# A change to a kernel

A Trainium2 kernel in Tile for eight cores. Each change is traced through the code before it is run; then its result is given, and at the end why.

## The inputs

From the reference program:

~~~python
kernel_name = 'mk_xattn_ffn_d2_seqx_r8_ca89b7'
~~~

The reference program's inputs, by name, type and shape, before any split over the cores:

~~~text
x: bfloat16 [64, 128, 128]
fside_BxSxS_0: bfloat16 [64, 128, 128]
ctx_1024: bfloat16 [64, 120, 128]
L0_xattn_Wq: bfloat16 [128, 128]
L0_xattn_bq: bfloat16 [128]
L0_xattn_Wk: bfloat16 [128, 128]
L0_xattn_bk: bfloat16 [128]
L0_xattn_Wv: bfloat16 [128, 128]
L0_xattn_bv: bfloat16 [128]
L0_xattn_Wp: bfloat16 [128, 128]
L0_xattn_bp: bfloat16 [128]
L0_ffn_wqkv: bfloat16 [24, 128]
L0_ffn_w1: bfloat16 [8, 704, 128]
L0_ffn_w2: bfloat16 [8, 128, 352]
L1_xattn_W_q: bfloat16 [128, 128]
L1_xattn_b_q: bfloat16 [128]
L1_xattn_W_k: bfloat16 [128, 128]
L1_xattn_b_k: bfloat16 [128]
L1_xattn_W_v: bfloat16 [128, 128]
L1_xattn_b_v: bfloat16 [128]
L1_xattn_W_o: bfloat16 [128, 128]
L1_xattn_b_o: bfloat16 [128]
L1_ffn_Wg: bfloat16 [8, 128]
L1_ffn_bg: bfloat16 [8]
L1_ffn_W1: bfloat16 [8, 64, 128]
L1_ffn_W2: bfloat16 [8, 128, 64]
~~~

## The kernel

This version passes the check below.

~~~python
from concourse import mybir
F32 = mybir.dt.float32
BF = mybir.dt.bfloat16
F16 = mybir.dt.float16
FR = mybir.dt.float32r
ACT = mybir.ActivationFunctionType
ALU = mybir.AluOpType
AX = mybir.AxisListType
EP = mybir.EngineType
NB = 8
S = 128
D = 128
SM = 120
H = 16
E0 = 8
F0 = 352
CAP = 64
SPIN = 368
EPS = 1e-5
SC = 8 ** -0.5
SHIFT = 6.0
FCH = [(0, 128), (128, 128), (224, 128)]
def input_shard_spec():
    b = (("core_a", "core_b", "hbm"), None, None)
    return {"x": b, "fside_BxSxS_0": b, "ctx_1024": b}
def kernel(tc, ins, outs):
    nc = tc.nc
    V, A, G, T, SY = nc.vector, nc.scalar, nc.gpsimd, nc.tensor, nc.sync
    out = outs[0]
    with (
        tc.sbuf_pool(name="cst", bufs=1) as cp,
        tc.sbuf_pool(name="wk", bufs=2) as wp,
        tc.psum_pool(name="pS", bufs=2) as pS,
        tc.psum_pool(name="pO", bufs=2) as pO,
        tc.psum_pool(name="pM", bufs=2) as pM,
    ):
        xin = [cp.tile([S, 4, D], BF, name="xin%d" % h) for h in range(2)]
        cxi = cp.tile([SM, NB, D], BF, name="cxi")
        wq = cp.tile([D, D], BF, name="wq")
        wk = cp.tile([D, D], BF, name="wk")
        wv = cp.tile([D, D], BF, name="wv")
        wpj = cp.tile([D, D], BF, name="wpj")
        brows = cp.tile([128, D], BF, name="brows")
        wrt = cp.tile([32, D], BF, name="wrt")
        fsT = cp.tile([D, NB, S], BF, name="fsT")
        cxT = cp.tile([D, NB, SM], BF, name="cxT")
        w1T = cp.tile([D, E0, 2 * F0], BF, name="w1T")
        w2T = cp.tile([128, 3, E0, D], BF, name="w2T")
        be = cp.tile([2, D], BF, name="be")
        warm1 = cp.tile([128, 1], F32, name="warm1")
        l1T = cp.tile([D, 4, D], BF, name="l1T")
        u1T = cp.tile([D, 4, 128], BF, name="u1T")
        u2T = cp.tile([128, 4, D], BF, name="u2T")
        junk = cp.tile([128, 512], BF, name="junk")
        V.memset(junk[:], 0.0)
        V.memset(brows[:], 0.0)
        V.memset(warm1[:], 0.0)
        A.activation(warm1[:], warm1[:], ACT.Exp)
        def row(eng, i, n, w=D, dst=brows):
            eng.dma_start(out=dst[i:i + 1, 0:w], in_=ins[n][:].rearrange("(o d) -> o d", o=1))
        def tload(dst, src):
            SY.dma_start_transpose(out=dst, in_=src)
        SY.dma_start(out=xin[0][:, 0, :], in_=ins["x"][0, :, :])
        SY.dma_start(out=xin[0][:, 1:4, :], in_=ins["x"][1:4, :, :].rearrange("b p d -> p b d"))
        A.dma_start(out=wk[:], in_=ins["L0_xattn_Wk"][:, :])
        A.dma_start(out=wq[:], in_=ins["L0_xattn_Wq"][:, :])
        row(A, 0, "L0_xattn_bq", dst=be)
        row(A, 1, "L0_xattn_bk", dst=be)
        tload(fsT[:].rearrange("d b q -> d (b q)"), ins["fside_BxSxS_0"][:, :, :].rearrange("b p d -> (b p) d"))
        A.dma_start(out=wv[:], in_=ins["L0_xattn_Wv"][:, :])
        tload(cxT[:].rearrange("d b q -> d (b q)"), ins["ctx_1024"][:, :, :].rearrange("b p d -> (b p) d"))
        SY.dma_start(out=cxi[:], in_=ins["ctx_1024"][:, :, :].rearrange("b p d -> p b d"))
        row(SY, 2, "L0_xattn_bv")
        SY.dma_start(out=wpj[:], in_=ins["L0_xattn_Wp"][:, :])
        row(SY, 3, "L0_xattn_bp")
        SY.dma_start(out=xin[1][:], in_=ins["x"][4:8, :, :].rearrange("b p d -> p b d"))
        SY.dma_start(out=wrt[0:24, :], in_=ins["L0_ffn_wqkv"][:, :])
        SY.dma_start(out=wrt[24:32, :], in_=ins["L1_ffn_Wg"][:, :])
        for i, n in ((4, "L1_xattn_b_q"), (5, "L1_xattn_b_k"), (6, "L1_xattn_b_v"), (7, "L1_xattn_b_o")):
            row(SY, i, n)
        row(SY, 8, "L1_ffn_bg", 8)
        for i, n in enumerate(["W_k", "W_v", "W_q", "W_o"]):
            tload(l1T[:, (1, 2, 0, 3)[i], :], ins["L1_xattn_" + n][:, :])
        tload(w1T[:].rearrange("d e f -> d (e f)"), ins["L0_ffn_w1"][:, :, :].rearrange("e f d -> (e f) d"))
        for c, (f0, fn) in enumerate(FCH):
            tload(w2T[:fn, c, :, :].rearrange("f e h -> f (e h)"), ins["L0_ffn_w2"][:, :, f0:f0 + fn].rearrange("e h f -> (e h) f"))
        tload(u1T[:].rearrange("d c r -> d (c r)"), ins["L1_ffn_W1"][:, :, :].rearrange("e r d -> (e r) d"))
        u2i = cp.tile([D, E0, 64], BF, name="u2i")
        SY.dma_start(out=u2i[:], in_=ins["L1_ffn_W2"][:, :, :].rearrange("e d r -> d e r"))
        ident = cp.tile([128, 128], BF, name="ident")
        identf = cp.tile([128, 128], F32, name="identf")
        mhalf = cp.tile([128, 4], F32, name="mhalf")
        G.memset(identf[:], 1.0)
        G.affine_select(out=identf[:], in_=identf[:], pattern=[[-1, 128]], compare_op=ALU.is_equal, fill=0.0, base=0, channel_multiplier=1)
        V.memset(mhalf[:], -0.5)
        hmg = cp.tile([128, 4, 4], F32, name="hmg")
        G.memset(hmg[:], 1.0)
        G.affine_select(out=hmg[:], in_=hmg[:], pattern=[[-8, 4], [-32, 4]], compare_op=ALU.is_ge, fill=0.0, base=0, channel_multiplier=1)
        G.affine_select(out=hmg[:], in_=hmg[:], pattern=[[8, 4], [32, 4]], compare_op=ALU.is_ge, fill=0.0, base=7, channel_multiplier=-1)
        V.tensor_copy(ident[:], identf[:])
        hm = cp.tile([128, 4], F32, name="hm")
        V.tensor_reduce(hm[:], hmg[:], axis=AX.X, op=ALU.add)
        vf = cp.tile([S, NB, H, 9], F16, name="vf")
        vc = cp.tile([SM, NB, H, 9], F16, name="vc")
        v1 = cp.tile([SM, NB, H, 9], BF, name="v1")
        wq32 = cp.tile([D, D], F32, name="wq32")
        wp32 = cp.tile([D, D], F32, name="wp32")
        V.tensor_copy(wq32[:], wq[:])
        warm = pS.tile([128, 2, 512], F32, name="S")
        def spin(n):
            for k in range(n):
                T.matmul(warm[:, k % 2, :], lhsT=junk[:, 0:128], rhs=junk[:], start=True, stop=True)
        def tpose(dst, srcs, evac=None, rows=128, cols=128, dt=BF):
            n = len(srcs)
            pt = pM.tile([128, n, 128], dt, name="M")
            idn = ident if dt == BF else identf
            for i, s in enumerate(srcs):
                p = s.shape[0]
                T.transpose(pt[:s.shape[1], i, :p], s, idn[:p, :p])
            (evac or V.tensor_copy)(dst, pt[:rows, :, :cols])
        def ln_norm(src, xn, i0, i1, pool=0):
            n = i1 - i0
            st = wp.tile([128, n, 6], F32, name="st%d" % n)
            mv = wp.tile([128, n, 2], F32, name="mv%d" % n)
            for i in range(n):
                V.bn_stats(st[:, i, :], src[:, i0 + i, :])
            for i in range(n):
                V.bn_aggr(mv[:, i, :], st[:, i, :])
            rs = wp.tile([128, n], F32, name="rs%d" % n)
            nm = wp.tile([128, n], F32, name="nm%d" % n)
            e = G if pool else V
            e.tensor_scalar(rs[:], mv[:, :, 1], EPS, None, op0=ALU.add)
            G.tensor_tensor(rs[:], rs[:], mhalf[:, :n], op=ALU.pow)
            if pool:
                G.tensor_tensor(nm[:], mv[:, :, 0], rs[:], op=ALU.mult)
                G.tensor_scalar(nm[:], nm[:], -1.0, None, op0=ALU.mult)
            else:
                V.scalar_tensor_tensor(nm[:], in0=mv[:, :, 0], scalar=-1.0, in1=rs[:], op0=ALU.mult, op1=ALU.mult)
            for i in range(n):
                e.tensor_scalar(xn[:, i0 + i, :], src[:, i0 + i, :], rs[:, i:i + 1], nm[:, i:i + 1], op0=ALU.mult, op1=ALU.add)
        def make_q(xnT, w, bi, dt, nm, i, pool=False):
            qp = pM.tile([128, 1, S], F32, name="M")
            T.matmul(qp[:, 0, :], lhsT=w, rhs=xnT[:, i, :], start=True, stop=True)
            qb = wp.tile([128, 4, S], dt, name="qb" + nm, tag="qb", bufs=5)
            mb = hm[:].rearrange("p (j o) -> p j o", o=1).to_broadcast([128, 4, S])
            if pool:
                qs = wp.tile([128, 1, S], F32, name="qs")
                if nm == "1":
                    A.activation(qs[:], qp[:], ACT.Identity, bias=bcol[:, bi:bi + 1])
                else:
                    V.tensor_scalar(qs[:], qp[:], bcol[:, bi:bi + 1], None, op0=ALU.add)
                G.tensor_tensor(qb[:], qs[:].to_broadcast([128, 4, S]), mb, op=ALU.mult)
            else:
                V.scalar_tensor_tensor(qb[:], in0=qp[:].to_broadcast([128, 4, S]), scalar=bcol[:, bi:bi + 1], in1=mb, op0=ALU.add, op1=ALU.mult)
            return qb
        def bias_mm(o, i, n, stop=False, start=False, rep=1):
            r = brows[:, :n] if rep == 1 else brows[:, :n].rearrange("p (o n) -> p o n", o=1).to_broadcast([128, rep, n])
            T.matmul(o, lhsT=ident[:, i:i + 1].to_broadcast([128, o.shape[0]]), rhs=r, start=start, stop=stop, skip_group_check=True)
        def v_proj(dst, xT, n, w, bi, hf):
            vp = pM.tile([128, 4, D], F32, name="M")
            bias_mm(vp[:n], bi, D, start=True, rep=4)
            for i in range(4):
                T.matmul(vp[:n, i, :], lhsT=xT[:, 4 * hf + i, :], rhs=w, start=False, stop=True, skip_group_check=True)
            V.tensor_copy(dst[:, 4 * hf:4 * hf + 4, :, 0:8], vp[:n].rearrange("p b (h e) -> p b h e", e=8))
        xr = [cp.tile([S, 4, D], F32, name="xr%d" % h) for h in range(2)]
        xo = [cp.tile([S, 2, D], BF, name="xo%d" % q) for q in range(4)]
        gd = cp.tile([128, 320], BF, name="gd")
        ones = cp.tile([128, 1], BF, name="ones")
        V.memset(ones[:], 1.0)
        flag = cp.tile([1, 1], mybir.dt.int32, name="flag")
        rds = [cp.tile([128, NB, H], F32, name="rd%d" % l) for l in range(2)]
        qbs, pts, ops, ob = {}, {}, {}, [None]
        def score(l, b, k):
            kT, kn, va = KT[l][k // 2]
            if k % 2 == 0:
                pts[l, b, k // 2] = wp.tile([128, H, S], BF if l else F16, name="P%d%d" % (k // 2, l), tag="P%d" % (k // 2))
            P, qb, gg = pts[l, b, k // 2], qbs[l, b], k % 2
            sp = pS.tile([128, 2, 512], F32, name="S")
            for g2 in range(2):
                g = 2 * gg + g2
                T.matmul(sp[:kn, g2, :], lhsT=kT[32 * g:32 * g + 32, b, :], rhs=qb[32 * g:32 * g + 32, :, :].rearrange("p j q -> p (j q)"), start=True, stop=True)
            A.activation(P[:kn, 8 * gg:8 * gg + 8, :].rearrange("p h q -> p (h q)"), sp[:kn, :, :].rearrange("p g n -> p (g n)"), ACT.Exp, scale=SC, bias=0.0 if l else -SHIFT)
        def score_max(l, b):
            kts, qb = KT[l], qbs[l, b]
            for ti in range(len(kts)):
                pts[l, b, ti] = wp.tile([128, H, S], BF if l else F16, name="P%d%d" % (ti, l), tag="P%d" % ti)
            for g in range(4):
                sp = pS.tile([128, 2, 512], F32, name="S")
                s4 = sp[:].rearrange("p t (j k) -> p t j k", j=4)
                mx = wp.tile([128, 2, 4], F32, name="mx")
                for ti, (kT, kn, va) in enumerate(kts):
                    for j in range(4):
                        T.matmul(s4[:, ti, j, :kn], lhsT=qb[32 * g:32 * g + 32, j, :], rhs=kT[32 * g:32 * g + 32, b, :], start=True, stop=True)
                    V.tensor_reduce(mx[:, ti, :], s4[:, ti, :, :kn], axis=AX.X, op=ALU.max)
                if len(kts) == 2:
                    V.tensor_tensor(mx[:, 0, :], mx[:, 0, :], mx[:, 1, :], op=ALU.max)
                u = wp.tile([128, 2, 4, 128], F32, name="u", bufs=1)
                for ti, (kT, kn, va) in enumerate(kts):
                    V.tensor_tensor(u[:, ti, :, :kn], s4[:, ti, :, :kn], mx[:, 0, :].rearrange("p (j o) -> p j o", o=1).to_broadcast([128, 4, kn]), op=ALU.subtract)
                    A.activation(u[:, ti, :, :kn], u[:, ti, :, :kn], ACT.Exp, scale=SC)
                    tpose(pts[l, b, ti][:kn, 4 * g:4 * g + 4, :], [u[:, ti, j, :kn] for j in range(4)], rows=kn, dt=F32)
        def check(l, b0, b1, eng):
            lo, hi = (1e-30, 1e30) if l else (1.0 / 60000.0, 32.0)
            r = rds[l][:, b0:b1, :].rearrange("p b h -> p (b h)")
            n = 16 * (b1 - b0)
            ge, le = wp.tile([128, n], BF, name="ge%d" % n), wp.tile([128, n], BF, name="le%d" % n)
            eng.tensor_scalar(ge[:], r, lo, None, op0=ALU.is_ge)
            eng.tensor_scalar(le[:], r, hi, None, op0=ALU.is_le)
            eng.tensor_tensor(gd[:, 128 * l + 16 * b0:128 * l + 16 * b1], ge[:], le[:], op=ALU.mult)
        def pv(l, b, ti, h0, h1):
            if ti == 0 and h0 == 0 and l:
                ob[0] = pO.tile([128, 512], F32, name="O")
            if ti == 0 and h0 == 0:
                ops[l, b] = ob[0][:, 0:9 * H].rearrange("p (h e) -> p h e", e=9)
            kT, kn, va = KT[l][ti]
            for h in range(h0, h1):
                T.matmul(ops[l, b][:, h, :], lhsT=pts[l, b, ti][:kn, h, :], rhs=va[:kn, b, h, :], start=ti == 0 and h == 0, stop=ti == len(KT[l]) - 1, skip_group_check=True)
        def norm(l, b):
            op, rd = ops[l, b], rds[l][:, b, :]
            V.reciprocal(rd, op[:, :, 8])
            on = wp.tile([128, H, 8], BF if l else F32, name="on%d" % l)
            V.tensor_tensor(on[:], op[:, :, 0:8], rd.rearrange("p (h o) -> p h o", o=1).to_broadcast([128, H, 8]), op=ALU.mult)
            ops[l, b] = on
        def turn(l, b):
            dt = BF if l else F32
            oT = wp.tile([128, 1, 128], dt, name="oT%d" % l)
            tpose(oT[:], [ops[l, b][:].rearrange("p h e -> p (h e)")], dt=dt)
            ops[l, b] = oT
        def proj(l, b):
            hf, i = b // 4, b % 4
            res = xr[hf] if l else xin[hf]
            yp = pM.tile([128, D], F32, name="M")
            bias_mm(yp[:], 7 if l else 3, D, start=True)
            T.matmul(yp[:], lhsT=ops[l, b][:, 0, :], rhs=l1T[:, 3, :] if l else wp32[:], start=False, stop=True, skip_group_check=True)
            V.tensor_tensor(xr[hf][:, i, :], yp[:], res[:, i, :], op=ALU.add)
        def ln_pair(q, dt, pool=0):
            xn = wp.tile([128, 2, D], dt, name="xn" if dt == BF else "xnf")
            ln_norm(xr[q // 2][:, 2 * (q % 2):2 * (q % 2) + 2, :], xn, 0, 2, pool)
            return xn
        def turn_pair(xn, dt):
            xnT = wp.tile([D, 2, S], dt, name="xnT" if dt == BF else "xnTf")
            tpose(xnT[:], [xn[:, i, :] for i in range(2)], dt=dt)
            return xnT
        def top2(lg):
            m8 = wp.tile([128, 2, 8], F32, name="m8")
            for i in range(2):
                V.max(m8[:, i, :], lg[:, i, :])
            t = wp.tile([128, 2, 2], F32, name="gt2")
            V.tensor_tensor(t[:, :, 0], m8[:, :, 0], m8[:, :, 1], op=ALU.subtract)
            A.activation(t[:, :, 0], t[:, :, 0], ACT.Tanh, scale=0.5)
            V.tensor_scalar(t[:, :, 1], t[:, :, 0], -0.5, 0.5, op0=ALU.mult, op1=ALU.add)
            mk = wp.tile([128, 2, 8], BF, name="mk")
            V.tensor_tensor(mk[:], lg[:], m8[:, :, 1:2].to_broadcast([128, 2, 8]), op=ALU.is_ge)
            g = wp.tile([128, 2, 8], F32, name="g")
            V.tensor_tensor(g[:], lg[:], m8[:, :, 0:1].to_broadcast([128, 2, 8]), op=ALU.is_ge)
            V.tensor_tensor(g[:], g[:], t[:, :, 0:1].to_broadcast([128, 2, 8]), op=ALU.mult)
            V.tensor_tensor(g[:], g[:], t[:, :, 1:2].to_broadcast([128, 2, 8]), op=ALU.add)
            gb = wp.tile([128, 2, 8], BF, name="gb")
            V.tensor_tensor(gb[:], g[:], mk[:], op=ALU.mult)
            return mk, gb
        def router(xnT, tanh_exp):
            rp = pM.tile([128, 2, 24], F32, name="M")
            for i in range(2):
                T.matmul(rp[:, i, :], lhsT=xnT[:, i, :], rhs=wrT32[:], start=True, stop=True)
            r = wp.tile([128, 2, 24], F32, name="r")
            V.tensor_copy(r[:], rp[:])
            p = wp.tile([128, 2, 8, 8], F32, name="rp")
            V.tensor_tensor(p[:], r[:, :, 0:8].rearrange("p b (e o) -> p b e o", o=1).to_broadcast([128, 2, 8, 8]),
                            r[:, :, 8:16].rearrange("p b (o j) -> p b o j", o=1).to_broadcast([128, 2, 8, 8]), op=ALU.mult)
            m = wp.tile([128, 2, 8], F32, name="rm")
            V.tensor_reduce(m[:], p[:], axis=AX.X, op=ALU.max)
            V.tensor_tensor(p[:], p[:], m[:].rearrange("p b (e o) -> p b e o", o=1).to_broadcast([128, 2, 8, 8]), op=ALU.subtract)
            pf = p[:].rearrange("p b e j -> p (b e j)")
            if tanh_exp:
                A.activation(pf, pf, ACT.Tanh, scale=0.5)
                u = wp.tile([128, 128], F32, name="rq")
                V.tensor_scalar(u[:], pf, -1.0, 1.0, op0=ALU.mult, op1=ALU.add)
                V.reciprocal(u[:], u[:])
                V.scalar_tensor_tensor(pf, in0=pf, scalar=1.0, in1=u[:], op0=ALU.add, op1=ALU.mult)
            else:
                A.activation(pf, pf, ACT.Exp)
            z = wp.tile([128, 2, 8], F32, name="rs2")
            V.tensor_reduce(z[:], p[:], axis=AX.X, op=ALU.add)
            V.tensor_tensor(p[:], p[:], r[:, :, 16:24].rearrange("p b (o j) -> p b o j", o=1).to_broadcast([128, 2, 8, 8]), op=ALU.mult)
            n = wp.tile([128, 2, 8], F32, name="rn")
            V.tensor_reduce(n[:], p[:], axis=AX.X, op=ALU.add)
            V.reciprocal(z[:], z[:])
            V.tensor_tensor(n[:], n[:], z[:], op=ALU.mult)
            return top2(n)
        xgs, ogTs, hss = {}, {}, {}
        def dispatch(q, tanh_exp, pool, actcopy, late=0):
            hf, o, c = q // 2 + 2 * late, 2 * (q % 2), {}
            if q % 2 == 0:
                xgs[hf] = wp.tile([D, E0, 4, CAP], BF, name="xg")
                ogTs[hf] = wp.tile([128, 4, 4, 128], BF, name="ogT")
            def d0():
                c["xn"] = ln_pair(q, F32, pool)
                c["xb"] = wp.tile([128, 2, D], BF, name="xb")
                G.tensor_copy(c["xb"][:], c["xn"][:])
            def d1():
                c["xnT"] = turn_pair(c["xn"], F32)
            def d2():
                c["mk"], c["gb"] = router(c["xnT"], tanh_exp)
            def d3():
                mk = c["mk"][:].rearrange("p b e -> p (b e)")
                rp = pM.tile([128, 16], F32, name="M")
                T.matmul(rp[:], lhsT=tri[:], rhs=mk, start=True, stop=True)
                rk = wp.tile([128, 16], BF, name="rk")
                V.scalar_tensor_tensor(rk[:], in0=mk, scalar=-192.0, in1=rp[:], op0=ALU.mult, op1=ALU.add)
                if late:
                    V.tensor_scalar(rk[:], rk[:], -float(CAP), None, op0=ALU.add)
                else:
                    V.tensor_scalar(gd[:, 256 + 16 * q:272 + 16 * q], rp[:], CAP - 0.5, None, op0=ALU.is_lt)
                oh = c["oh"] = wp.tile([128, CAP, 16], BF, name="oh")
                V.tensor_tensor(oh[:], iot[:], rk[:].rearrange("p (o b) -> p o b", o=1).to_broadcast([128, CAP, 16]), op=ALU.is_equal)
                og = c["og"] = wp.tile([128, CAP, 16], BF, name="og")
                V.tensor_tensor(og[:], oh[:], c["gb"][:].rearrange("p b e -> p (b e)").rearrange("p (o b) -> p o b", o=1).to_broadcast([128, CAP, 16]), op=ALU.mult)
            def d4(i):
                gp = pM.tile([128, E0, CAP], F32, name="M")
                T.matmul(gp[:], lhsT=c["xb"][:, i, :], rhs=c["oh"][:, :, 8 * i:8 * i + 8].rearrange("p s e -> p e s"), start=True, stop=True)
                (A.copy if actcopy else V.tensor_copy)(xgs[hf][:, :, o + i, :], gp[:])
            def d5():
                pt = pM.tile([128, 2, 4, 128], BF, name="M")
                for i in range(2):
                    for pr in range(4):
                        for e2 in range(2):
                            T.transpose(pt[64 * e2:64 * e2 + 64, i, pr, :], c["og"][:, :, 8 * i + 2 * pr + e2], ident[:])
                (A.copy if actcopy else V.tensor_copy)(ogTs[hf][:, o:o + 2], pt[:])
            return [d0, d1, d2, d3, lambda: d4(0), lambda: d4(1), d5]
        hh, hps = {}, {}
        def ex_up(hf, st):
            pr, ci = divmod(st, 3)
            f0, fn = FCH[ci]
            xg = xgs[hf]
            sp = pS.tile([128, 2, 2, 256], F32, name="S")
            for ag in range(2):
                for e2 in range(2):
                    T.matmul(sp[:, ag, e2, :], lhsT=w1T[:, 2 * pr + e2, F0 * ag + f0:F0 * ag + f0 + fn], rhs=xg[:, 2 * pr + e2, :, :].rearrange("d b s -> d (b s)"), start=True, stop=True)
            sl = wp.tile([128, 512], BF, name="sl", bufs=3)
            A.activation(sl[:], sp[:, 0, :, :].rearrange("p e n -> p (e n)"), ACT.Silu)
            h = hh[hf, st] = wp.tile([128, 2, 4, CAP], BF, name="h", bufs=4)
            hv, gv = h[:].rearrange("p e b s -> p (e b s)"), sp[:, 1, :, :].rearrange("p e n -> p (e n)")
            if ci == 1:
                gs = wp.tile([128, 512], BF, name="gs")
                A.copy(gs[:], gv)
                V.tensor_tensor(hv, gs[:], sl[:], op=ALU.mult)
            else:
                V.tensor_tensor(hv, gv, sl[:], op=ALU.mult)
        def ex_down(hf, st):
            pr, ci = divmod(st, 3)
            if st == 0:
                hss[hf] = wp.tile([128, 4, 4, D], BF, name="hs")
            if ci == 0:
                hps[hf] = pO.tile([128, 4, D], F32, name="O")
            hp, h = hps[hf], hh[hf, st]
            for b in range(4):
                for e2 in range(2):
                    T.matmul(hp[64 * e2:64 * e2 + 64, b, :], lhsT=h[:, e2, b, :], rhs=w2T[:, ci, 2 * pr + e2, :], start=(ci == 0 and b == 0), stop=ci == 2, skip_group_check=True)
            if ci == 2:
                A.copy(hss[hf][:, pr], hp[:])
        def ex_join(hf, bs=(0, 1, 2, 3)):
            n = len(bs)
            yp = pM.tile([128, n, D], F32, name="M")
            for b in bs:
                for pr in range(4):
                    T.matmul(yp[:, b - bs[0], :], lhsT=ogTs[hf][:, b, pr, :], rhs=hss[hf][:, pr, b, :], start=pr == 0, stop=pr == 3)
            xv = xr[hf % 2][:, bs[0]:bs[0] + n, :]
            V.tensor_tensor(xv, yp[:], xv, op=ALU.add)
        def ffn1(q):
            hf, o, c = q // 2, 2 * (q % 2), {}
            def f0():
                c["xn"] = ln_pair(q, BF)
                c["xrr"] = wp.tile([128, 2, D], FR, name="xrr")
                A.copy(c["xrr"][:], xr[hf][:, o:o + 2, :])
            def f1():
                c["xnT"] = turn_pair(c["xn"], BF)
            def f2():
                rp = pM.tile([128, 2, 8], F32, name="M")
                for i in range(2):
                    T.matmul(rp[:, i, :], lhsT=c["xnT"][:, i, :], rhs=wrT[:, 0, 24:32], start=True, stop=False, skip_group_check=True)
                    bias_mm(rp[:, i, :], 8, 8, stop=True)
                lg = wp.tile([128, 2, 8], F32, name="lg")
                V.tensor_copy(lg[:], rp[:])
                _, c["gt"] = top2(lg)
            def f3(c2):
                sp = c["sp", c2] = pS.tile([128, 2, 2, 256], F32, name="S")
                for k in range(2):
                    T.matmul(sp[:, 0, k, :], lhsT=u1T[:, 2 * c2 + k, :], rhs=c["xnT"][:].rearrange("d b q -> d (b q)"), start=True, stop=True)
                sl = c["sl", c2] = wp.tile([128, 512], BF, name="sl", bufs=3)
                A.activation(sl[:], sp[:, 0, :, :].rearrange("p k n -> p (k n)"), ACT.Gelu)
            def f4(c2):
                sp = c["sp", c2]
                for k in range(2):
                    for i in range(2):
                        for e2 in range(2):
                            e = 2 * (2 * c2 + k) + e2
                            T.matmul(sp[64 * e2:64 * e2 + 64, 1, k, 128 * i:128 * i + 128], lhsT=c["gt"][:, i, e:e + 1].to_broadcast([128, 64]), rhs=ident[:], start=True, stop=True)
                h = c["h", c2] = wp.tile([128, 2, 256], BF, name="h1", tag="h", bufs=4)
                V.tensor_tensor(h[:].rearrange("p k n -> p (k n)"), sp[:, 1, :, :].rearrange("p k n -> p (k n)"), c["sl", c2][:], op=ALU.mult)
            def f5(c2):
                if c2 == 0:
                    c["acc"] = pO.tile([128, 2, D], F32, name="O")
                    for t in range(2):
                        for i in range(2):
                            T.matmul(c["acc"][:, t, :], lhsT=sel[:, i, t, :], rhs=c["xrr"][:, i, :], start=t == 0 and i == 0, stop=False, skip_group_check=True)
                for k in range(2):
                    for t in range(2):
                        T.matmul(c["acc"][:, t, :], lhsT=c["h", c2][:, k, :].rearrange("p (n t) -> p t n", t=2)[:, t, :], rhs=u2T[:, 2 * c2 + k, :], start=False, stop=(c2 == 1 and k == 1), skip_group_check=True)
            def f6():
                A.copy(xo[q][:], c["acc"][:])
            return dict(f0=f0, f1=f1, f2=f2, f3=f3, f4=f4, f5=f5, f6=f6)
        bcol = cp.tile([128, 32], F32, name="bcol")
        kfT = cp.tile([D, NB, S], FR, name="kfT")
        cxR = cp.tile([D, NB, SM], FR, name="cxR")
        def k_proj(hf):
            kp = pM.tile([128, 512], F32, name="M")
            T.matmul(kp[:], lhsT=wk[:], rhs=fsT[:, 4 * hf:4 * hf + 4, :].rearrange("d b q -> d (b q)"), start=True, stop=True)
            A.activation(kfT[:, 4 * hf:4 * hf + 4, :].rearrange("d b q -> d (b q)"), kp[:], ACT.Identity, bias=bcol[:, 1:2])
        xnA = wp.tile([128, 4, D], F32, name="xnf")
        xnTA = wp.tile([D, 4, S], F32, name="xnTf")
        with tc.manual_schedule(engines={EP.PE, EP.Pool}):
            spin(17)
            ln_norm(xin[0], xnA, 0, 1)
            ln_norm(xin[0], xnA, 1, 4)
            tpose(xnTA[:, 0:1, :], [xnA[:, 0, :]], dt=F32)
            pt = pM.tile([128, 2], BF, name="M")
            T.transpose(pt[:, :], be[:], ident[:2, :2])
            V.tensor_copy(bcol[:, 0:2], pt[:, 0:2])
            spin(3)
            qbs[0, 0] = make_q(xnTA, wq32[:], 0, FR, "0", 0)
            spin(2)
            k_proj(0)
            spin(3)
        A.copy(cxR[:, 0:4], cxT[:, 0:4])
        for t, n in ((vf, S), (vc, SM), (v1, SM)):
            V.memset(t[:n, :, :, 8:9], 1.0)
        for h in range(2):
            G.tensor_copy(vc[:, 4 * h:4 * h + 4, :, 0:8], cxi[:, 4 * h:4 * h + 4, :].rearrange("p b (h e) -> p b h e", e=8))
            if h == 0:
                G.tensor_copy(wp32[:], wpj[:])
        G.tensor_copy(cxR[:, 4:8], cxT[:, 4:8])
        tri = cp.tile([128, 128], BF, name="tri")
        G.memset(tri[:], 1.0)
        G.affine_select(out=tri[:], in_=tri[:], pattern=[[1, 128]], compare_op=ALU.is_gt, fill=0.0, base=0, channel_multiplier=-1)
        self_ = cp.tile([128, 2, 2, 128], F32, name="self_")
        sel = cp.tile([128, 2, 2, 128], FR, name="sel")
        iot_i = cp.tile([128, CAP], mybir.dt.int32, name="iot_i")
        G.iota(iot_i[:], pattern=[[1, CAP]], base=-192, channel_multiplier=0)
        iot = cp.tile([128, CAP, 16], BF, name="iot")
        G.tensor_copy(iot[:], iot_i[:].rearrange("p (s o) -> p s o", o=1).to_broadcast([128, CAP, 16]))
        wrT = cp.tile([D, 1, 32], BF, name="wrT")
        wrT32 = cp.tile([D, 24], F32, name="wrT32")
        k1T = cp.tile([D, NB, SM], BF, name="k1T")
        def k1_proj(hf):
            kp = pM.tile([128, 4 * SM], F32, name="M")
            T.matmul(kp[:], lhsT=l1T[:, 1, :], rhs=cxT[:, 4 * hf:4 * hf + 4, :].rearrange("d b q -> d (b q)"), start=True, stop=True)
            V.tensor_scalar(k1T[:, 4 * hf:4 * hf + 4, :].rearrange("d b q -> d (b q)"), kp[:], bcol[:, 5:6], None, op0=ALU.add)
        def small():
            pt = pM.tile([128, 128], BF, name="M")
            T.transpose(pt[:, :], brows[:], ident[:])
            V.tensor_copy(bcol[:, 2:16], pt[:, 2:16])
            tpose(wrT[:], [wrt[:]], cols=32)
            V.tensor_copy(wrT32[:], wrT[:, 0, 0:24])
        def u2_turn():
            tpose(u2T[:], [u2i[:, 2 * c:2 * c + 2, :].rearrange("d e r -> d (e r)") for c in range(4)], evac=lambda o, i: V.tensor_scalar(o, i, 2.0, None, op0=ALU.mult))
        KT = [[(cxR, SM, vc), (kfT, S, vf)], [(k1T, SM, v1)]]
        xnB = wp.tile([128, 4, D], F32, name="xnf4", tag="xnf4")
        xnTB = wp.tile([D, 4, S], F32, name="xnTf4", tag="xnTf4")
        todo = {}
        def at(t, *fs):
            todo.setdefault(t, []).extend(fs)
        def set_q(l, b, xT, w, bi, dt, nm, i, pool):
            def f():
                qbs[l, b] = make_q(xT, w, bi, dt, nm, i, pool)
            return f
        def run(t):
            for f in todo.pop(t, ()):
                f()
        at(0, lambda: tpose(xnTA[:, 1:4, :], [xnA[:, i, :] for i in range(1, 4)], dt=F32))
        for b in range(1, 4):
            at((1, 3, 5)[b - 1], set_q(0, b, xnTA, wq32[:], 0, FR, "0", b, b > 1))
        at(2, lambda: v_proj(vf, fsT, S, wv[:], 2, 0))
        at(5, lambda: k_proj(1))
        at(8, lambda: ln_norm(xin[1], xnB, 0, 4, 4))
        at(10, lambda: tpose(xnTB[:], [xnB[:, i, :] for i in range(4)], dt=F32))
        at(9, lambda: v_proj(vf, fsT, S, wv[:], 2, 1))
        at(12, small)
        for i in range(4):
            at(13 + 3 * i, set_q(0, 4 + i, xnTB, wq32[:], 0, FR, "0", i, True))
        at(14, lambda: k1_proj(0))
        at(15, lambda: v_proj(v1, cxT, SM, l1T[:, 2, :], 6, 0))
        at(17, lambda: k1_proj(1))
        at(18, lambda: v_proj(v1, cxT, SM, l1T[:, 2, :], 6, 1))
        at(20, u2_turn)
        at(21, lambda: G.memset(w2T[0:32, 2, :, :], 0.0))
        def make_sel():
            G.memset(self_[:], 1.0)
            G.affine_select(out=self_[:], in_=self_[:], pattern=[[128, 2], [-1, 2], [-2, 128]], compare_op=ALU.is_equal, fill=0.0, base=0, channel_multiplier=1)
            G.tensor_copy(sel[:], self_[:])
        at(46, make_sel)
        for b in range(8):
            t = 4 * b
            at(t + 3, lambda b=b: pv(0, b, 0, 0, 16))
            at(t + 4, lambda b=b: pv(0, b, 1, 0, 8))
            at(t + 5, lambda b=b: (pv(0, b, 1, 8, 16), norm(0, b)))
            at(t + 7, lambda b=b: turn(0, b))
            at(t + 8, lambda b=b: proj(0, b))
        ds = [dispatch(q, q >= 2, q < 2, q >= 1) for q in range(4)]
        for q, sl in ((0, (12, 15, 16, 22, 24, 25, 26)), (1, (20, 23, 24, 29, 31, 31, 33)), (2, (28, 31, 32, 37, 39, 39, 40)), (3, (36, 39, 40, 45, 47, 47, 48))):
            for k, t in enumerate(sl):
                at(t, ds[q][k])
        with tc.manual_schedule(engines={EP.PE}):
            for t in range(32):
                score(0, t // 4, t % 4)
                if t % 4 == 2:
                    ob[0] = pO.tile([128, 512], F32, name="O")
                if t > 1:
                    T.matmul(ob[0][:, 512 - SPIN:], lhsT=junk[:, 0:128], rhs=junk[:, 0:SPIN], start=t % 4 == 2, stop=True, skip_group_check=True)
                run(t)
            for t in range(12):
                ex_up(0, t)
                run(32 + t)
                if t > 1:
                    ex_down(0, t - 2)
            ex_down(0, 10)
            run(44)
            ex_down(0, 11)
            def l1_q(q):
                c = {}
                def a():
                    c["xn"] = ln_pair(q, BF)
                def d():
                    c["xnT"] = turn_pair(c["xn"], BF)
                def e(i):
                    qbs[1, 2 * q + i] = make_q(c["xnT"], l1T[:, 0, :], 4, BF, "1", i, q < 2)
                return [a, d, lambda: e(0), lambda: e(1)]
            la, lb, lc, ld = [l1_q(q) for q in range(4)]
            run(45)
            ex_join(0, (0, 1))
            run(46)
            ex_join(0, (2, 3))
            run(47)
            for t, f in ((0, la[0]), (1, lb[0]), (4, la[1]), (6, la[2]), (7, la[3]), (8, lb[1]), (9, lb[2]), (10, lb[3])):
                at(t + 48, f)
            for t in range(12):
                ex_up(1, t)
                run(48 + t)
                if t > 1:
                    ex_down(1, t - 2)
            ex_down(1, 10)
            ex_down(1, 11)
            score(1, 0, 0)
            ex_join(1, (0, 1))
            score(1, 0, 1)
            ex_join(1, (2, 3))
            F = [ffn1(q) for q in range(4)]
            for b in range(8):
                t = 2 * b
                at(t + 103, lambda b=b: (pv(1, b, 0, 0, 16), norm(1, b)))
                at(t + 105, lambda b=b: turn(1, b))
                at(t + 106, lambda b=b: proj(1, b))
            for t, f in ((2, lc[0]), (3, ld[0]), (4, lc[1]), (5, lc[2]), (6, lc[3]), (6, ld[1]), (7, ld[2]), (8, ld[3])):
                at(t + 100, f)
            for q, sl in ((0, (9, 12, 13)), (1, (13, 16, 17)), (2, (17, 20, 21))):
                at(100 + sl[0], F[q]["f0"])
                at(100 + sl[1], F[q]["f1"])
                at(100 + sl[2], F[q]["f2"])
            at(111, lambda: check(0, 0, 8, G))
            at(115, lambda: check(1, 0, 6, G))
            for t in range(2, 16):
                score(1, t // 2, t % 2)
                run(100 + t)
            every = [cp.tile([128, 8, 2 * D], BF, name="every%d" % q) for q in range(4)]
            ov = out[:, :, :].rearrange("(r q b) p d -> q r (b p d)", r=8, q=4)
            def send(q):
                with tc.collective(replica_groups=[list(range(8))], shared_outs=[every[q][:]], sems=1) as cc:
                    (recv,) = cc.sems
                    inc = cc.remote_dma_broadcast_einops(every[q][:], xo[q][:].rearrange("p b d -> p (b d)"), remote_sem=recv, repeat="R p f -> S p R f")
                    cc.wait_inc(recv, inc, acquire=[every[q][:]])
                for r in range(0, 8, 4):
                    SY.dma_start(out=ov[q, r:r + 4].rearrange("r (p x) -> p r x", p=128), in_=every[q][:, r:r + 4, :])
            def fin(f):
                return [lambda: f["f3"](0), lambda: f["f3"](1), lambda: f["f4"](0), lambda: f["f4"](1), lambda: f["f5"](0), lambda: (f["f5"](1), f["f6"]())]
            a0, a1, a2, a3 = [fin(F[q]) for q in range(4)]
            run(116)
            a0[0](), a0[1]()
            run(117)
            a0[2](), a0[3]()
            run(118)
            a1[0](), a0[4](), a1[1](), a0[5]()
            check(1, 6, 8, V)
            fp = pM.tile([1, 320], F32, name="M")
            T.matmul(fp[:], lhsT=ones[:], rhs=gd[:], start=True, stop=True)
            fm = wp.tile([1, 1], F32, name="fm")
            V.tensor_reduce(fm[:], fp[:], axis=AX.X, op=ALU.min)
            V.tensor_scalar(flag[:], fm[:], 127.5, None, op0=ALU.is_lt)
            run(119), run(120)
            a1[2](), a1[3](), a1[4]()
            run(121)
            a1[5](), a2[0](), a2[1]()
            run(122)
            a2[2](), a2[3](), a2[4](), a2[5]()
            assert not todo
            def redo():
                for hf in range(2):
                    xn = wp.tile([128, 4, D], F32, name="xnf4", tag="xnf4")
                    xnT = wp.tile([D, 4, S], F32, name="xnTf4", tag="xnTf4")
                    ln_norm(xin[hf], xn, 0, 4)
                    tpose(xnT[:], [xn[:, i, :] for i in range(4)], dt=F32)
                    for i in range(4):
                        b = 4 * hf + i
                        qbs[0, b] = make_q(xnT, wq32[:], 0, FR, "0", i)
                        score_max(0, b)
                        ob[0] = pO.tile([128, 512], F32, name="O")
                        pv(0, b, 0, 0, 16)
                        pv(0, b, 1, 0, 16)
                        norm(0, b)
                        turn(0, b)
                        proj(0, b)
                    for late in range(2):
                        for q in range(2 * hf, 2 * hf + 2):
                            for f in dispatch(q, False, 0, False, late):
                                f()
                    for k in (hf, hf + 2):
                        for t in range(12):
                            ex_up(k, t)
                            ex_down(k, t)
                        ex_join(k, (0, 1))
                        ex_join(k, (2, 3))
                    for q in range(2 * hf, 2 * hf + 2):
                        for f in l1_q(q):
                            f()
                        for b in (2 * q, 2 * q + 1):
                            score_max(1, b)
                            pv(1, b, 0, 0, 16)
                            norm(1, b)
                            turn(1, b)
                            proj(1, b)
                        if q < 3:
                            f = ffn1(q)
                            f["f0"](), f["f1"](), f["f2"]()
                            for g in fin(f):
                                g()
            bad = nc.values_load(flag[0:1, 0:1], min_val=0, max_val=1, skip_runtime_bounds_check_because="the result of a comparison is 0 or 1")
            with tc.If(bad > 0):
                redo()
            F[3]["f0"]()
            send(0)
            send(1)
            send(2)
            F[3]["f1"]()
            a3[0](), a3[1]()
            F[3]["f2"]()
            a3[2](), a3[3](), a3[4](), a3[5]()
            send(3)
~~~

## The check

Each version is built for the chip and then run in the instruction-level simulator with its race detector on. The run must end, and the outputs must be finite and agree with the reference within bounds. A version can fail by a data race, a semaphore race, a deadlock, NaN or inf, wrong values, a read of memory that it has not written, or a refusal by the build. The simulator fills memory that was never written with NaN and refuses most reads of bytes that still belong to an earlier tile. Tile gives a tile its slot at its first write; tiles of one tag take their slots in the order in which the code first writes them, while other ready work may be reordered; a deadlock over slots is found when the kernel is built.

## Change 1, to the kernel above

~~~diff
--- before.py
+++ after.py
@@ -233,15 +233,17 @@
             bias_mm(yp[:], 7 if l else 3, D, start=True)
             T.matmul(yp[:], lhsT=ops[l, b][:, 0, :], rhs=l1T[:, 3, :] if l else wp32[:], start=False, stop=True, skip_group_check=True)
             V.tensor_tensor(xr[hf][:, i, :], yp[:], res[:, i, :], op=ALU.add)
-        def ln_pair(q, dt, pool=0):
-            xn = wp.tile([128, 2, D], dt, name="xn" if dt == BF else "xnf")
+        def ln_pair(q, dt, pool=0, xn=None):
+            if xn is None:
+                xn = wp.tile([128, 2, D], dt, name="xn" if dt == BF else "xnf")
             ln_norm(xr[q // 2][:, 2 * (q % 2):2 * (q % 2) + 2, :], xn, 0, 2, pool)
             return xn
-        def turn_pair(xn, dt):
-            xnT = wp.tile([D, 2, S], dt, name="xnT" if dt == BF else "xnTf")
+        def turn_pair(xn, dt, xnT=None):
+            if xnT is None:
+                xnT = wp.tile([D, 2, S], dt, name="xnT" if dt == BF else "xnTf")
             tpose(xnT[:], [xn[:, i, :] for i in range(2)], dt=dt)
             return xnT
-        def top2(lg):
+        def top2(lg, gb=None):
             m8 = wp.tile([128, 2, 8], F32, name="m8")
             for i in range(2):
                 V.max(m8[:, i, :], lg[:, i, :])
@@ -255,7 +257,8 @@
             V.tensor_tensor(g[:], lg[:], m8[:, :, 0:1].to_broadcast([128, 2, 8]), op=ALU.is_ge)
             V.tensor_tensor(g[:], g[:], t[:, :, 0:1].to_broadcast([128, 2, 8]), op=ALU.mult)
             V.tensor_tensor(g[:], g[:], t[:, :, 1:2].to_broadcast([128, 2, 8]), op=ALU.add)
-            gb = wp.tile([128, 2, 8], BF, name="gb")
+            if gb is None:
+                gb = wp.tile([128, 2, 8], BF, name="gb")
             V.tensor_tensor(gb[:], g[:], mk[:], op=ALU.mult)
             return mk, gb
         def router(xnT, tanh_exp):
@@ -366,14 +369,16 @@
                     T.matmul(yp[:, b - bs[0], :], lhsT=ogTs[hf][:, b, pr, :], rhs=hss[hf][:, pr, b, :], start=pr == 0, stop=pr == 3)
             xv = xr[hf % 2][:, bs[0]:bs[0] + n, :]
             V.tensor_tensor(xv, yp[:], xv, op=ALU.add)
+        keep = [(cp.tile([128, 2, D], BF, name="kxn%d" % q), cp.tile([D, 2, S], BF, name="kxT%d" % q), cp.tile([128, 2, 8], BF, name="kgt%d" % q), cp.tile([128, 2, D], FR, name="kxr%d" % q)) for q in (2, 3)]
         def ffn1(q):
             hf, o, c = q // 2, 2 * (q % 2), {}
+            kxn, kxT, kgt, kxr = keep[q - 2] if q >= 2 else (None,) * 4
             def f0():
-                c["xn"] = ln_pair(q, BF)
-                c["xrr"] = wp.tile([128, 2, D], FR, name="xrr")
-                A.copy(c["xrr"][:], xr[hf][:, o:o + 2, :])
+                c["xn"] = ln_pair(q, BF, xn=kxn)
+                c["xrr"] = kxr or wp.tile([128, 2, D], FR, name="xrr")
+                G.tensor_copy(c["xrr"][:], xr[hf][:, o:o + 2, :])
             def f1():
-                c["xnT"] = turn_pair(c["xn"], BF)
+                c["xnT"] = turn_pair(c["xn"], BF, kxT)
             def f2():
                 rp = pM.tile([128, 2, 8], F32, name="M")
                 for i in range(2):
@@ -381,7 +386,7 @@
                     bias_mm(rp[:, i, :], 8, 8, stop=True)
                 lg = wp.tile([128, 2, 8], F32, name="lg")
                 V.tensor_copy(lg[:], rp[:])
-                _, c["gt"] = top2(lg)
+                _, c["gt"] = top2(lg, kgt)
             def f3(c2):
                 sp = c["sp", c2] = pS.tile([128, 2, 2, 256], F32, name="S")
                 for k in range(2):
@@ -561,7 +566,7 @@
                 at(t + 106, lambda b=b: proj(1, b))
             for t, f in ((2, lc[0]), (3, ld[0]), (4, lc[1]), (5, lc[2]), (6, lc[3]), (6, ld[1]), (7, ld[2]), (8, ld[3])):
                 at(t + 100, f)
-            for q, sl in ((0, (9, 12, 13)), (1, (13, 16, 17)), (2, (17, 20, 21))):
+            for q, sl in ((0, (9, 12, 13)), (1, (13, 16, 17)), (2, (17, 19, 21))):
                 at(100 + sl[0], F[q]["f0"])
                 at(100 + sl[1], F[q]["f1"])
                 at(100 + sl[2], F[q]["f2"])
@@ -572,34 +577,35 @@
                 run(100 + t)
             every = [cp.tile([128, 8, 2 * D], BF, name="every%d" % q) for q in range(4)]
             ov = out[:, :, :].rearrange("(r q b) p d -> q r (b p d)", r=8, q=4)
-            def send(q):
-                with tc.collective(replica_groups=[list(range(8))], shared_outs=[every[q][:]], sems=1) as cc:
-                    (recv,) = cc.sems
-                    inc = cc.remote_dma_broadcast_einops(every[q][:], xo[q][:].rearrange("p b d -> p (b d)"), remote_sem=recv, repeat="R p f -> S p R f")
-                    cc.wait_inc(recv, inc, acquire=[every[q][:]])
-                for r in range(0, 8, 4):
-                    SY.dma_start(out=ov[q, r:r + 4].rearrange("r (p x) -> p r x", p=128), in_=every[q][:, r:r + 4, :])
+            def send(qs):
+                with tc.collective(replica_groups=[list(range(8))], shared_outs=[every[q][:] for q in qs], sems=len(qs)) as cc:
+                    inc = {}
+                    for q, recv in zip(qs, cc.sems):
+                        inc[q] = cc.remote_dma_broadcast_einops(every[q][:], xo[q][:].rearrange("p b d -> p (b d)"), remote_sem=recv, repeat="R p f -> S p R f")
+                    for q, recv in zip(qs, cc.sems):
+                        cc.wait_inc(recv, inc[q], acquire=[every[q][:]])
+                for q in qs:
+                    for r in range(0, 8, 4):
+                        SY.dma_start(out=ov[q, r:r + 4].rearrange("r (p x) -> p r x", p=128), in_=every[q][:, r:r + 4, :])
             def fin(f):
                 return [lambda: f["f3"](0), lambda: f["f3"](1), lambda: f["f4"](0), lambda: f["f4"](1), lambda: f["f5"](0), lambda: (f["f5"](1), f["f6"]())]
             a0, a1, a2, a3 = [fin(F[q]) for q in range(4)]
             run(116)
             a0[0](), a0[1]()
             run(117)
-            a0[2](), a0[3]()
-            run(118)
-            a1[0](), a0[4](), a1[1](), a0[5]()
             check(1, 6, 8, V)
             fp = pM.tile([1, 320], F32, name="M")
             T.matmul(fp[:], lhsT=ones[:], rhs=gd[:], start=True, stop=True)
             fm = wp.tile([1, 1], F32, name="fm")
             V.tensor_reduce(fm[:], fp[:], axis=AX.X, op=ALU.min)
             V.tensor_scalar(flag[:], fm[:], 127.5, None, op0=ALU.is_lt)
-            run(119), run(120)
-            a1[2](), a1[3](), a1[4]()
+            a0[2](), a0[3]()
+            run(118), run(119)
+            a1[0](), a0[4](), a1[1](), a0[5]()
+            run(120)
+            F[3]["f0"]()
             run(121)
-            a1[5](), a2[0](), a2[1]()
-            run(122)
-            a2[2](), a2[3](), a2[4](), a2[5]()
+            a1[2](), a1[3](), a1[4](), a1[5]()
             assert not todo
             def redo():
                 for hf in range(2):
@@ -636,20 +642,22 @@
                             norm(1, b)
                             turn(1, b)
                             proj(1, b)
+                        f = F[q] if q >= 2 else ffn1(q)
+                        f["f0"]()
                         if q < 3:
-                            f = ffn1(q)
-                            f["f0"](), f["f1"](), f["f2"]()
+                            f["f1"](), f["f2"]()
+                        if q < 2:
                             for g in fin(f):
                                 g()
             bad = nc.values_load(flag[0:1, 0:1], min_val=0, max_val=1, skip_runtime_bounds_check_because="the result of a comparison is 0 or 1")
             with tc.If(bad > 0):
                 redo()
-            F[3]["f0"]()
-            send(0)
-            send(1)
-            send(2)
+            A.activation(warm1[:], warm1[:], ACT.Gelu)
+            send((0, 1))
             F[3]["f1"]()
-            a3[0](), a3[1]()
+            a2[0](), a2[1]()
             F[3]["f2"]()
+            a3[0](), a2[2](), a2[3](), a2[4]()
+            a3[1](), a2[5]()
             a3[2](), a3[3](), a3[4](), a3[5]()
-            send(3)
+            send((2, 3))
~~~

### Trace

1. The hunks, in order.
 - `ln_pair`, `turn_pair`, `top2`: each takes an optional destination tile.
 - `keep`: two sets of four `cp` tiles for q = 2 and 3.
 - `ffn1`: q ≥ 2 uses those tiles, and the `xrr` copy moves from ScalarE to GpSimd.
 - `f2`: passes `kgt` to `top2`.
 - Slots for q = 2: `f1` moves from 120 to 119.
 - `send(qs)`: one collective for two tiles with two semaphores.
 - Runs 116 to 121: `check`, `fp` and `flag` move earlier, the finishing stages of F0 and F1 are reordered, F2's finish leaves, and `F[3]["f0"]` comes in before the If.
 - `redo`: reuses `F[2]` and `F[3]`, and finishes only q < 2.
 - Tail: a Gelu warm-up, `send((0, 1))`, F2 and F3 interleaved over pool `pS` (tag "S"), `send((2, 3))`.

2. Space for `keep`: kxn is 2·128·2 = 512 B, kxT 512 B, kgt 32 B and kxr 1024 B, so about 2 KiB per q and 4 KiB over both. The large items (`every` 16 KiB, `w1T` 11 KiB, `P0`/`P1` 16 KiB, `qb` 10 KiB, the FFN tiles) come roughly to 165–180 KiB, clear of the 208 KiB the Trainium skill gives as usable on its SBUF page. The growth is not a refusal on these lines.

3. Is `G.tensor_copy(c["xrr"][:], xr[hf][:, o:o + 2, :])` legal? Both operands are SBUF, so the GpSimd bar on PSUM does not apply. A write of FR from GpSimd already exists in `G.tensor_copy(sel[:], self_[:])`, and the values are plain fp32. The expression `kxr or wp.tile(...)` needs a tile object to be true; nothing printed makes it false.

4. Are the moved reads written first? `check(1, 6, 8, V)` reads `rds[1]` for b = 6 and 7. `norm(1, b)` sits at 103 + 2b, so b = 6 is at 115 and b = 7 at 117, and `check` follows `run(117)`. `check(1, 0, 6, G)` at 115 needs b = 5, normed at 113. The columns of `gd` are 0–127 and 128–223 from G, 224–255 from V, and 256–319 from the four `d3` calls, so all 320 are written before `fp`.

5. Does `f0` see finished residuals? `proj(1, b)` is at 106 + 2b. For q = 2, b = 4 and 5 land at 114 and 116, and `f0` is at 117. For q = 3, b = 6 and 7 land at 118 and 120, and `F[3]["f0"]()` follows `run(120)`. F2's `f1` at 119 follows its `f0`, and `f2` at 121 follows `f1`. Nothing is placed at 122, so dropping `run(122)` leaves `todo` empty for the assert.

6. Does the If leave the right tiles behind? Inside `redo`, `f = F[q] if q >= 2 else ffn1(q)` writes the same `keep` tiles: F2 rewrites kxn, kxr, kxT and kgt, and F3 rewrites kxn and kxr. The stages after the If read those names on either branch. For q < 2, `fin(f)` rewrites `xo[0]` and `xo[1]` before `send((0, 1))`.

7. The collective. Both broadcasts go out, then each wait names its own `recv` from `cc.sems` and its own `inc[q]`. The two semaphores are distinct, so one broadcast's arrivals cannot satisfy the other's wait. The collective's internals are not printed.

8. Slots of tag "S" ahead of the If. `pS` has `bufs=2`, and each "S" tile is [128, 2, 2, 256] F32, 4 KiB or two banks. `f3(c2)` allocates one and writes `sp[:, 0, ...]`; `f4(c2)` later writes `sp[:, 1, ...]` and its `V.tensor_tensor` reads it, which is the last access.
 - `a0[0]`, `a0[1]`: F0 takes slots 0 and 1.
 - `a0[2]`, `a0[3]`: both `f4` run, so both slots come free.
 - `a1[0]`, `a1[1]`: F1 takes slots 0 and 1.
 - `a1[2]`, `a1[3]`: both come free.
No "S" tile is asked for between F1's pair and its `f4` pair. "sl" with `bufs=3` holds F0's two and F1's first, and F0's first has already been read by its `f4(0)`. This stretch works.

9. The body of the If takes "S" from free slots, since F1 has finished before it. In `redo`, each `fin` runs its six stages consecutively, and `ex_up` and `score_max` consume their tiles within a step. No cycle arises there.

10. Slots of tag "S" after the If, in code order:
 - `a2[0]`: F2 `f3(0)` takes one slot, called X.
 - `a2[1]`: F2 `f3(1)` takes the other, Y.
 - `F[3]["f2"]()`: uses `pM` only.
 - `a3[0](), a2[2](), a2[3](), a2[4]()`: F3 `f3(0)` comes first and asks for a third "S" tile.
Can X be free by then? F2's tile in X is written again by `f4(0)`, which is `a2[2]`, through `T.matmul(sp[64 * e2:..., 1, k, ...])`, and is read by that stage's `V.tensor_tensor`. Its release depends on both, and both follow `a3[0]` in the code. Y likewise waits for `a2[3]`.

11. Could TensorE run `a2[2]` ahead of `a3[0]`? The tail is indented inside `with tc.manual_schedule(engines={EP.PE}):`, the block that opens before `for t in range(32)`, so the PE instructions keep code order. F3's `f3(0)` matmul therefore waits for slot X, X waits for F2's `f4(0)` matmuls and VectorE read, and those matmuls sit behind F3's matmul on the PE queue. That is a closed cycle. It does not depend on timing or on the If, because these instructions are outside it.

12. Was the same shape present before? The earlier tail finished all of F2 (`a2[2]` to `a2[5]`) before the If and ran F3 alone, holding two "S" tiles at most. The new interleaving needs three with two slots. The later `a3[1]` follows F2's `f4` pair and would not close a second cycle.

13. Remaining places. "sl" peaks at three (F2's two and F3's first), which fits `bufs=3`. "O" holds F2's `acc` until `f6`, and F3's is the second. `warm1` was memset and passed through Exp before the Gelu, so its value is finite.

14. Weighing: residual order, `keep` tiles, `redo` and the semaphores hold up. The third "S" tile in `a3[0]`, requested before F2's gates are written, makes a certain cycle over slots under the manual PE order. The forecast is that the build stops on this deadlock before any simulation.

Verdict before the run: it deadlocks (chance of passing: 4 in 100).

### Result

The version deadlocked.

~~~text
concourse.bass_interp.DeadlockException: Deadlock detected!
Tile S_6682 (needed by I-6683, InstMatmult from kernel.py::393) is waiting for a slot of tag 'S' (without tag= or offset=, a tile's tag is its name) of pool 'pS' (bufs=2); all of that tag's slots are held by S_6651, S_6656.
If the tiles on a line above must be live at the same time, raise bufs= for their tag or give some of them another tag.
Core 0, ins I-6684, InstMatmult from kernel.py::393 deadlocked waiting for instruction I-6683, InstMatmult from kernel.py::393 to start in instruction I-6684
Core 0, ins I-6686, InstActivation from kernel.py::395 deadlocked waiting for instruction I-6684, InstMatmult from kernel.py::393 to complete in instruction I-6686
Core 0, ins I-6686, InstActivation from kernel.py::395 deadlocked waiting for instruction I-6683, InstMatmult from kernel.py::393 to complete in instruction I-6686
Core 0, ins I-6687, InstMatmult from kernel.py::402 deadlocked waiting for instruction I-6684, InstMatmult from kernel.py::393 to start in instruction I-6687
Core 0, ins I-6688, InstMatmult from kernel.py::402 deadlocked waiting for instruction I-6687, InstMatmult from kernel.py::402 to start in instruction I-6688
Core 0, ins I-6689, InstMatmult from kernel.py::402 deadlocked waiting for instruction I-6687, InstMatmult from kernel.py::402 to start in instruction I-6689
Core 0, ins I-6690, InstMatmult from kernel.py::402 deadlocked waiting for instruction I-6688, InstMatmult from /opt
~~~

## Trying a fix

Steps 10 and 11 found it: `S_6682`, needed by `I-6683`, is F3's first `f3` tile; `S_6651` and `S_6656` are F2's pair. `I-6687` is the `f4` matmul queued behind. F2's `f4(0)` must precede `a3[0]`; `a3[1]` already follows `a2[3]`.

~~~diff
--- before.py
+++ after.py
@@ -658,5 +658,5 @@
             a2[0](), a2[1]()
             F[3]["f2"]()
-            a3[0](), a2[2](), a2[3](), a2[4]()
+            a2[2](), a3[0](), a2[3](), a2[4]()
             a3[1](), a2[5]()
             a3[2](), a3[3](), a3[4](), a3[5]()
~~~

With `a2[2]` first, its matmuls and VectorE read free one "S" slot for `a3[0]`, and `a2[3]` frees the other for `a3[1]`, so two slots suffice. "sl" peaks at three of three, "h" at four of four and "O" at two of two; no space is added. The remaining risk is a fault hidden so far in the two-semaphore collective or in the `keep` tiles across the If, and it weighs less than the closed cycle. Chance of passing: 82 in 100.

The patched version passed the check.

The run confirms that with `a2[2]` first the build completes and the check passes; the patched version was not run on a chip. The patch cures the fault and keeps change 1. It gives up only issuing F3's first `f3` before F2's `f4(0)`. The forecast's `"sl" peaks at three of three, "h" at four of four` is wrong: in the patched order each has two live tiles at most. Its "O" count of two is wrong as well: `a2[5]` ends with the `f6` that reads F2's `acc`, and `a3[4]` asks for F3's only after it, so one is live at a time. A pass cannot show which arm of the If ran.

## Why change 1 failed

A first write to a tile waits while all `bufs` slots of its tag are held. Under the order that `tc.manual_schedule(engines={EP.PE})` fixes for TensorE, the wait never ends when the release of every held tile needs a matmul that stands behind that write. The rule comes from the code and the message. In change 1 F2's pair holds both "S" slots, and the `f4` matmuls that each release needs stand behind F3's first `f3`. Before the change, F2 finished all its stages before F3 asked for an "S" tile, so two slots were enough. The deadlock is found when the kernel is built, so no program exists and nothing reaches a chip.

The trace in hindsight. Steps 10 and 11 decided it. Step 13's "'sl' peaks at three (F2's two and F3's first)" counts the failing code order, but F3's first `sl` is not reached there, because its matmul has no slot. In the patched version `a2[2]` reads F2's first `sl` ahead of F3's first, so two are live at a time. Step 2's total of 165–180 KiB was a guess without a sum, and step 7 left the collective's internals open. The patched version's pass shows that the tiles fit, though not their total, and that the collective and the `keep` tiles hold for the check on the path that ran. Step 8 also counts "sl" too high: `a0[2]` and `a0[3]` have read both of F0's before `a1[0]` asks for F1's first. Whether the redo arm ran is not printed, so that arm's values are not settled here.

To carry over. When the stages of two chains are interleaved under a manual PE order, count the live tiles of each shared tag at every request. Once every slot of the tag is held, a stage whose first write to another is a matmul must come after every matmul that the release of one held tile needs. A last read on an engine whose order is not fixed may still stand later in the code, as long as it needs nothing behind the request.
